# A change to a kernel

A Trainium2 kernel in raw Bass. Each change is traced through the code before it is run; then its result is given, and at the end why.

## The inputs

From the reference program:

~~~python
kernel_name = 'mk_perceiver_d4_seqx_r4_d2b91f'
~~~

The reference program's inputs, by name, type and shape:

~~~text
x: float32 [16, 64, 256]
ctx_1024: float32 [16, 256, 256]
mask_BxSxS2_ff0: float32 [16, 64, 256]
mask_BxS2_if0: int32 [16, 256]
mask_BxS2_bf0: bool [16, 256]
L0_xattn_ln_g: float32 [256]
L0_xattn_ln_b: float32 [256]
L0_xattn_cln_g: float32 [256]
L0_xattn_cln_b: float32 [256]
L0_xattn_Wq: float32 [256, 1024]
L0_xattn_Wkv: float32 [256, 128]
L0_xattn_Wout: float32 [1024, 256]
L0_xattn_W1: float32 [256, 2048]
L0_xattn_W2: float32 [1024, 256]
L0_attn_w_qkv: float32 [768, 256]
L0_attn_w_fc: float32 [256, 256]
L0_attn_b_fc: float32 [256]
L0_attn_gamma: float32 [256]
L0_attn_beta: float32 [256]
L0_ffn_gate_w: float32 [256, 8]
L0_ffn_c_fc: float32 [8, 256, 1024]
L0_ffn_fc_bias: float32 [8, 1, 1024]
L0_ffn_c_proj: float32 [8, 1024, 256]
L0_ffn_proj_bias: float32 [8, 1, 256]
L1_xattn_W: float32 [256, 256]
L1_xattn_b: float32 [256]
L1_attn_wq: float32 [256, 256]
L1_attn_wk_a: float32 [64, 256]
L1_attn_wk_b: float32 [256, 64]
L1_attn_wv_a: float32 [64, 256]
L1_attn_wv_b: float32 [256, 64]
L1_attn_wo: float32 [256, 256]
L1_ffn_ln1_w: float32 [256]
L1_ffn_ln1_b: float32 [256]
L1_ffn_w1: float32 [1024, 256]
L1_ffn_b1: float32 [1024]
L1_ffn_ln2_w: float32 [1024]
L1_ffn_ln2_b: float32 [1024]
L1_ffn_w2: float32 [256, 1024]
L1_ffn_b2: float32 [256]
L2_xattn_Wq: float32 [256, 256]
L2_xattn_bq: float32 [256]
L2_xattn_Wk: float32 [256, 256]
L2_xattn_bk: float32 [256]
L2_xattn_Wv: float32 [256, 256]
L2_xattn_bv: float32 [256]
L2_xattn_Wo: float32 [256, 256]
L2_xattn_bo: float32 [256]
L2_attn_k: float32 [2048, 256]
L2_attn_v: float32 [2048, 256]
L2_ffn_Wg: float32 [8, 256]
L2_ffn_W1: float32 [8, 256, 1024]
L2_ffn_b1: float32 [8, 1024]
L2_ffn_W2: float32 [8, 1024, 256]
L2_ffn_b2: float32 [8, 256]
L3_xattn_Wq: float32 [256, 64]
L3_xattn_bq: float32 [64]
L3_xattn_Wo: float32 [64, 256]
L3_xattn_bo: float32 [256]
L3_attn_Wi: float32 [256, 64]
L3_attn_bi: float32 [64]
L3_attn_conv_w: float32 [5, 64]
L3_attn_conv_b: float32 [64]
L3_attn_Wp: float32 [64, 64]
L3_attn_bp: float32 [64]
L3_attn_Wh: float32 [64, 3]
L3_attn_bh: float32 [3]
L3_attn_Wq: float32 [64, 64]
L3_attn_bq: float32 [64]
L3_attn_Wk: float32 [64, 64]
L3_attn_bk: float32 [64]
L3_attn_Wv: float32 [64, 64]
L3_attn_bv: float32 [64]
L3_attn_W1: float32 [256, 64]
L3_attn_b1: float32 [64]
L3_attn_W2: float32 [64, 64]
L3_attn_b2: float32 [64]
L3_attn_Wo: float32 [64, 256]
L3_attn_bo: float32 [256]
L3_ffn_Wg: float32 [8, 256]
L3_ffn_W1: float32 [8, 256, 1024]
L3_ffn_b1: float32 [8, 1024]
L3_ffn_W2: float32 [8, 1024, 256]
L3_ffn_b2: float32 [8, 256]
~~~

## The kernel

This version passes the check below. Parts that the changes do not touch are left out, as marked.

~~~python
from contextlib import ExitStack
from itertools import zip_longest
import concourse.bass as bass
from concourse import mybir
ALU = mybir.AluOpType
ACT = mybir.ActivationFunctionType
F32 = mybir.dt.float32
BF16 = mybir.dt.bfloat16
I32 = mybir.dt.int32
U32 = mybir.dt.uint32
AX = mybir.AxisListType.X
P = 128
BATCH, SEQ, KEYS, D = 16, 64, 256, 256
TOKENS = BATCH * SEQ
# ... lines 15 to 20 stand in the diff
HALF = 512
STATE, KSIZE, CHUNK = 64, 5, 16
EXPERT_ROW = 2 * DC * HID + HB + D
# ... lines 24 to 32 left out
CONSTS = [
# ... lines 34 to 46 left out
PARAMS_B = [
# ... lines 48 to 53 left out
PARAMS_E = [
# ... lines 55 to 73 left out
    return sum(length(s) for _, _, s in params)
def view(region, at, shape, parts=P):
# ... lines 76 to 81 left out
def views(region, params):
    at, out = 0, {}
    for name, parts, shape in params:
# ... lines 85 to 89 left out
        self.region, self.at = region, 0
# ... lines 91 to 96 left out
    for _ in zip_longest(*programs):
        pass
class Chain:
    def __init__(self, eng, sem):
        self.eng, self.sem, self.n = eng, sem, 0
    def go(self, ins):
        ins.then_inc(self.sem, 1)
        self.n += 1
    def settle(self):
        self.eng.wait_ge(self.sem, self.n)
# ... lines 107 to 109 left out
    def step(self, ins):
        self.go(ins)
        yield
        self.settle()
class Signals:
    def __init__(self, nc, ctx, count):
        self.free = [ctx.enter_context(nc.semaphore(f"signal{n}")) for n in range(count)]
# ... lines 117 to 127 left out
def build(nc, ctx, dram, out):
    def sb(name, shape, dt=F32):
        return ctx.enter_context(nc.sbuf_tensor(name, shape, dt))
    X = sb("X", [P, TILES, D])
    XNT_ALL = sb("XNT_all", [P, DC, TOKENS])
    CONST = sb("constants", [P, width(CONSTS)])
    PARAM = sb("params", [P, max(width(PARAMS_A), width(PARAMS_B) + width(PARAMS_E))])
# ... lines 135 to 137 left out
    REGION = sb("work", [P, 21600])
# ... lines 139 to 144 left out
    PS = ctx.enter_context(nc.psum_tensor("PS", [P, 4096], F32))
    K = views(CONST, CONSTS)
# ... lines 147 to 149 left out
    S = Signals(nc, ctx, 132)
    PARAMS_LOADED = ctx.enter_context(nc.semaphore("params_loaded"))
    A_LOADED = [ctx.enter_context(nc.semaphore(f"params_a_loaded{n}")) for n in range(2)]
    SCATTERED = ctx.enter_context(nc.semaphore("scattered"))
    FETCHED_Y = [ctx.enter_context(nc.semaphore(f"fetched{n}")) for n in range(2 * TILES)]
    SLOTS_CLEARED = ctx.enter_context(nc.semaphore("slots_cleared"))
    slots_in = nc.dram_tensor("slots_in", (SLOTS + 2 * TOKENS, D), F32).ap()
    slots_out = nc.dram_tensor("slots_out", (SLOTS + 3 * P, D), F32).ap()
    class Lane:
        def __init__(self, n):
            self.n = n
            at = 2048 * n
            self.psS, self.psA, self.psO = PS[:, at:at + 1024], PS[:, at + 1024:at + 1536], PS[:, at + 1536:at + 2048]
            self.stats = sb(f"bn_stats{n}", [P, 4, 2, 6])
# ... lines 164 to 169 stand in the diff
    LANES = [Lane(0), Lane(1)]
    def end():
        nc.all_engine_barrier(sems_to_clear=S.all)
# ... lines 173 to 180 left out
        for _ in range(3):
# ... lines 182 to 185 left out
        for j, src in enumerate(sources):
# ... lines 187 to 200 left out
    def affine_norm(L, c, sources, g, b, twice=False):
        n = len(sources)
        yield from statistics(L, c, [src for src, _ in sources])
# ... lines 204 to 210 left out
        for j, (src, dst) in enumerate(sources):
# ... lines 212 to 214 left out
        for j, (_, dst) in enumerate(sources):
# ... lines 216 to 218 left out
    def product(out_, lhsT, rhs, n, first=True, last_=True):
        for i in range(n):
            last = nc.tensor.matmul(out_, lhsT(i), rhs(i), start=(first and i == 0), stop=(last_ and i == n - 1))
        return last
# ... lines 223 to 228 left out
    def transpose_x_scalar(L, act, tag):
        yield
        act.wait_ge(L.S(tag + " turned"), 1)
        nc.scalar.copy(L.XNT.rearrange("p c t -> p (c t)"), L.psA[:, 0:D]).then_inc(L.S(tag + " xnT"), 1)
# ... lines 233 to 246 stand in the diff
            last.then_inc(L.S(tag + " scores"), 1)
        yield
        for name, count in ready:
            pe.wait_ge(L.S(name), count)
        scores(0)
        for u, (b, pairs) in enumerate(todo):
            if u and between:
                yield from between(u)
# ... lines 255 to 261 stand in the diff
            last.then_inc(L.S(tag + " probs turned"), 1)
            yield
            pe.wait_ge(L.S(tag + " probsT"), u + 1)
            for n, p in enumerate(pairs):
                for s in range(2):
                    at = column(p, s)
                    last = product(
                        L.psO[64 * b:64 * b + 64, at:at + dv],
# ... lines 270 to 276 stand in the diff
        def masked_maximum(u):
            yield
            dve.wait_ge(L.S(tag + " scores"), u + 1)
            src = half(L.psS, u, n * nk).rearrange("p (h k) -> p h k", k=nk)
            if mask is not None:
                sm = half(L.SM, u, n * nk).rearrange("p (h k) -> p h k", k=nk)
# ... lines 283 to 290 stand in the diff
            dve.wait_ge(L.S(tag + " exp"), (u + 1) * n)
            c.do(nc.vector.reciprocal(of_unit(L.recs, u), of_unit(L.sums, u)))
            pr = half(L.PR, u, n * nk).rearrange("p (h k) -> p h k", k=nk)
            nc.vector.tensor_tensor(pr, pr, of_unit(L.recs, u).unsqueeze(2).broadcast_to([P, n, nk]), ALU.mult)\
# ... lines 295 to 301 stand in the diff
        src = L.psS if mask is None else L.SM
# ... lines 303 to 310 stand in the diff
        yield from exps(0)
        for u in range(len(todo)):
            yield
            act.wait_ge(L.S(tag + " probs turned"), u + 1)
            m = n * (nk // kc) * P
            nc.scalar.copy(half(L.PT, u, m)[0:kc, :], half(L.psS, u, m)[0:kc, :]).then_inc(L.S(tag + " probsT"), 1)
            if u + 1 < len(todo):
                yield from exps(u + 1)
            if after:
                yield from after(u)
    def project_tensor(L, pe, tag, weight):
        yield
        pe.wait_ge(L.S(tag + " o"), 1)
        for i in range(DC):
            last = nc.tensor.transpose(L.psS[:, i * P:(i + 1) * P], L.OO[:, i * P:(i + 1) * P], ident)
        last.then_inc(L.S(tag + " o turned"), 1)
        yield
# ... lines 328 to 337 stand in the diff
    def residual(L, dve, c, tag, bias):
        yield
        dve.wait_ge(L.S(tag + " y"), 1)
        yield from c.step(nc.vector.tensor_tensor(L.XT, L.XT, L.psA[:, 0:D], ALU.add))
        if bias is not None:
            yield from c.step(nc.vector.tensor_tensor(L.XT, L.XT, bias, ALU.add))
    def tell(L, name):
        nc.vector.tensor_copy(L.one[7][:], L.mv[:, 0, 0:1]).then_inc(L.S(name), 1)
# ... lines 346 to 350 left out
    def to_experts_vector(L, dve, c, t):
# ... lines 352 to 356 left out
        yield from c.step(nc.vector.tensor_copy(XNT_ALL[:, :, bass.ds(t * P, P)], L.psA[:, 0:D].rearrange("p (c t) -> p c t", t=P)))
    def head_queries(L, c, src, tag):
# ... lines 359 to 378 stand in the diff
            def _(sp):
                for L in LANES:
                    load(L, sp, 2 * i + L.n)
            @block.vector
            def _(dve):
                in_turn(*(vector(L, dve, Chain(dve, L.S("vector")), 2 * i + L.n) for L in LANES))
            @block.scalar
            def _(act):
                in_turn(*(scalar(L, act) for L in LANES))
            @block.tensor
            def _(pe):
                in_turn(*(tensor(L, pe) for L in LANES))
        end()
    with nc.Block(no_gpsimd_drain=True) as block:
        @block.sync
        def _(sp):
            sp.dma_start(X[:], dram["x"]).then_inc(S("loaded"), 16)
            sp.dma_start(CONST[:], dram["consts"]).then_inc(S("loaded"), 16)
            for n, (at, end_) in enumerate(((0, FIRST_OF_A), (FIRST_OF_A, width(PARAMS_A)))):
                sp.dma_start(PARAM[:, at:end_], dram["params_a"][:, at:end_]).then_inc(A_LOADED[n], 16)
            sp.wait_ge(S("loaded"), 32)
            sp.wait_ge(S("zeros"), 1)
            zeros = W1Q[:].rearrange("p a b -> p (a b)").bitcast(F32)
            for at in range(0, SLOTS, CLEARING):
                n = min(P, (SLOTS - at) // 4)
                sp.dma_start(slots_in[at:at + 4 * n, :].rearrange("(p a) d -> p (a d)", a=4), zeros[0:n, :])\
                    .then_inc(SLOTS_CLEARED, 16)
        @block.vector
        def _(dve):
            nc.vector.memset(W1Q[:], 0.0).then_inc(S("zeros"), 1)
    end()
    A = views(PARAM, PARAMS_A)
    work = Work(REGION)
    for L in LANES:
        L.XT, L.XN, L.XNT = work(D), work(D), work(DC, P)
        L.SM, L.PR, L.PT = work(1024), work(1024), work(1024)
        L.OO, L.OT = work(512), work(512)
        L.CTX, L.CTXT = work(4, D), work(DC, 512)
        L.KT, L.V, L.QT = work(512), work(4, 64), work(2, 8, SEQ)
        L.MASK = work(2, KEYS)
        L.HH, L.HHT = work(1024), L.CTX.rearrange("p j d -> p (j d)")
        L.V256 = L.HHT[:, 0:D]
        L.QK = L.HH[:, 0:512].rearrange("p (c t) -> p c t", t=P)
    def a_load(L, sp, t):
        sp.dma_start(L.CTX.rearrange("p j d -> p (j d)"), stacked("ctx", t)).then_inc(L.S("ctx"), 16)
        sp.dma_start(L.MASK.rearrange("p b k -> p (b k)"), stacked("mask_f", t)).then_inc(L.S("mask"), 16)
    def a_vector(L, dve, c, t):
# ... lines 426 to 429 left out
        dve.wait_ge(L.S("ctx"), 16)
# ... lines 431 to 440 left out
        dve.wait_ge(L.S("mask"), 16)
# ... lines 442 to 446 left out
        nc.vector.tensor_copy(L.V256, L.psO[:, 0:D]).then_inc(L.S("l0a values"), 1)
# ... lines 448 to 456 left out
        dve.wait_ge(L.S("l0a value sums"), 1)
        nc.vector.tensor_scalar(L.OO[:, 0:D], L.psO[:, 0:D], L.one[4][:], None, ALU.mult).then_inc(L.S("l0a o"), 1)
# ... lines 459 to 466 left out
    def a_scalar(L, act):
# ... lines 468 to 472 left out
        for h in range(2):
            yield
            act.wait_ge(L.S("hidden"), h + 1)
            nc.scalar.activation(L.OO, L.psS[:, 512:1024], ACT.Tanh, scale=0.5).then_inc(L.S("tanh"), 1)
        yield
        act.wait_ge(L.S("ctx turned"), 1)
        nc.scalar.copy(L.CTXT.rearrange("p c t -> p (c t)"), L.psS).then_inc(L.S("ctxT"), 1)
        yield
        act.wait_ge(L.S("l0x kv"), 1)
        nc.scalar.copy(L.KT, L.psA).then_inc(L.S("l0x kvs"), 1)
        nc.scalar.copy(L.V.rearrange("p j d -> p (j d)"), L.psO[:, 0:256]).then_inc(L.S("l0x kvs"), 1)
        yield
        act.wait_ge(L.S("hidden turned"), 1)
        nc.scalar.copy(L.HHT, L.psS).then_inc(L.S("hiddenT"), 1)
        def evict(u):
            if u % 4 == 3:
                yield
                act.wait_ge(L.S("l0x mixed"), u + 1)
                nc.scalar.copy(L.OO, L.psO).then_inc(L.S("l0x o"), 1)
                yield
                act.wait_ge(L.S("l0x o turned"), u // 4 + 1)
                nc.scalar.copy(L.OT, L.psS[:, 512:1024]).then_inc(L.S("l0x oT"), 1)
# ... lines 495 to 509 left out
    def a_tensor(L, pe):
# ... lines 511 to 550 left out
        def query(b, p):
# ... lines 552 to 601 left out
    def experts(layer, turn, capacity, softmax_first, next_params, side=None, store_output=False):
        size = capacity or FREE_BLOCK
        blocks = EXPERTS if capacity else FREE_BLOCKS
        parts = [(u * P, min(P, size - u * P)) for u in range(-(-size // P))]
        passes = (blocks - 1) // 2
        side = side or NoSideWork()
        work = Work(REGION)
# ... lines 609 to 637 left out
        with nc.Block(no_gpsimd_drain=True) as block:
            @block.sync
            def _(sp):
                sp.dma_start(GATE_W[:], dram[layer + "_gate_w"]).then_inc(S("gate_w"), 16)
                side.load(aside)
                if capacity:
                    sp.dma_start(WEIGHTS[0], dram[layer + "_experts"][0:P, :]).then_inc(S("weights"), 16)
                else:
                    sp.wait_ge(S("slots"), 1)
                    expert = sp.value_load(EXPERT_OF_BLOCK[0:1, 0:1], min_val=0, max_val=EXPERTS - 1)
                    sp.dma_start(WEIGHTS[0], stacked(layer + "_experts", expert)).then_inc(S("weights"), 16)
                for name, at, params in next_params:
                    sp.dma_start(PARAM[:, at:at + width(params)], dram[name]).then_inc(PARAMS_LOADED, 16)
                sp.wait_ge(SCATTERED, 16 * 2 * TILES * turn)
                for u, (at, n) in enumerate(parts):
                    sp.dma_start(ROWS[0][0:n, u, :], slots_in[at:at + n, :]).then_inc(S("rows"), 16)
                sp.wait_ge(S("rows"), 16 * len(parts))
                sp.wait_ge(S("weights"), 16)
            @block.gpsimd
            def _(pool):
                pool.wait_ge(SLOTS_CLEARED, 16 * CLEARINGS)
                pool.wait_ge(S("slots"), 1)
                for n in range(2 * TILES):
                    nc.gpsimd.indirect_dma_start(slots_in[:, :], bass.IndirectOffsetOnAxis(ap=SLOT_TO[:, n:n + 1], axis=0),
                                                 XN_ALL[:, n % TILES, :], None).then_inc(SCATTERED, 16)
            @block.tensor
            def _(pe):
                pe.wait_ge(S("gate_w"), 16)
                for t in range(TILES):
                    last = product(PS[:, t * EXPERTS:(t + 1) * EXPERTS], lambda i: XNT_ALL[:, i, t * P:(t + 1) * P],
                                   lambda i: GATE_W[:, i * EXPERTS:(i + 1) * EXPERTS], DC)
                last.then_inc(S("logits"), 1)
                pe.wait_ge(S("choices"), 1)
                nc.tensor.matmul(PS[:, 2048:2176], K["tri"], CHOICE.rearrange("p n e -> p (n e)"),
                                 start=True, stop=True)
                nc.tensor.matmul(PS[:, 2560:2688], K["ones"], CHOICE.rearrange("p n e -> p (n e)"),
                                 start=True, stop=True).then_inc(S("counts"), 1)
                side.sizes_tensor(pe)
                pe.wait_ge(S("rows"), 16 * len(parts))
                turn_slots(ROWS[0])
            @block.scalar
            def _(act):
                act.wait_ge(S("to exp"), 1)
                if softmax_first:
                    nc.scalar.activation(VALUES, VALUES, ACT.Exp).then_inc(S("exp"), 1)
                else:
                    nc.scalar.activation(A8, A8, ACT.Exp).then_inc(S("exp"), 1)
            @block.vector
            def _(dve):
# ... lines 687 to 769 left out
        def some_blocks(i, count, more):
            ahead = [1] * (count == 2) + [0] * more
            with nc.Block(no_gpsimd_drain=True) as block:
                @block.sync
                def _(sp):
# ... lines 775 to 801 left out
                def _(pe):
                    for m in range(count):
                        if m:
                            pe.wait_ge(S("weights"), 16)
                            pe.wait_ge(S("slots here"), DC)
                        for j in range(HB):
                            n = m * HB + j
                            if n >= 4:
                                pe.wait_ge(S("gelu"), n - 3)
                            product(PS[:, n % 4 * 512:n % 4 * 512 + size], lambda q: W1[m][:, q, j * P:(j + 1) * P],
                                    lambda q: SLOTS_T[m][:, q, :], DC).then_inc(S("up"), 1)
                        if m < len(ahead):
                            pe.wait_ge(S(f"rows {ahead[m]}"), 16 * len(parts))
                            if m:
                                pe.wait_ge(S("slots here"), DC)
                            turn_slots(ROWS[ahead[m]])
                        pe.wait_ge(S("gelu"), (m + 1) * HB)
                        for u, (at, n) in enumerate(parts):
                            k = m * len(parts) + u
                            if k >= 2:
                                pe.wait_ge(S("y"), k - 1)
                            product(DOWN[k % 2][0:n, :], lambda q: HT[:, q, at:at + n], lambda q: W2[m][:, q, :], HB)\
                                .then_inc(S("down"), 1)
                @block.scalar
                def _(act):
                    for m in range(count):
                        if m:
                            act.wait_ge(S("down"), m * len(parts))
                        for j in range(HB):
                            n = m * HB + j
                            act.wait_ge(S("up"), n + 1)
                            nc.scalar.activation(HT[:, j, :], PS[:, n % 4 * 512:n % 4 * 512 + size],
                                                 ACT.Gelu, bias=B1[m][:, j:j + 1]).then_inc(S("gelu"), 1)
                @block.vector
                def _(dve):
                    if ahead and not capacity:
                        nc.vector.tensor_copy(EXPERT_AHEAD[:, 0:len(ahead)], EXPERT_OF_BLOCK[:, bass.ds(2 * i + 1, len(ahead))])\
                            .then_inc(S("experts ahead"), 1)
                    for m in range(count):
                        if m < len(ahead):
                            keep_slots(dve, m, ahead[m])
                        for u, (at, n) in enumerate(parts):
                            k = m * len(parts) + u
                            dve.wait_ge(S("down"), k + 1)
                            if m and not u:
                                dve.wait_ge(S("y stored"), 32 * len(parts))
                            nc.vector.tensor_tensor(Y[m][0:n, u, :], DOWN[k % 2][0:n, :], B2[m][0:n, :], ALU.add)\
                                .then_inc(S("y"), 1)
# ... lines 850 to 854 left out
        with nc.Block(no_gpsimd_drain=True) as block:
            @block.gpsimd
            def _(pool):
                for n in by_tile:
                    nc.gpsimd.indirect_dma_start(FETCHED[:, n, :], None, slots_out[0:(blocks + 1) * size, :],
                                                 bass.IndirectOffsetOnAxis(ap=SLOT_FROM[:, n:n + 1], axis=0))\
                        .then_inc(FETCHED_Y[n], 16)
            @block.tensor
            def _(pe):
                side.rotate_tensor(pe)
            @block.vector
            def _(dve):
                side.rotate_vector(dve, Chain(dve, S("vector")))
                for m, n in enumerate(by_tile):
                    dve.wait_ge(FETCHED_Y[n], 16 * turn)
                    if n >= TILES:
                        dve.wait_ge(S("weighted"), m)
                    nc.vector.scalar_tensor_tensor(X[:, n % TILES, :], FETCHED[:, n, :], WEIGHT[:, n:n + 1],
                                                   X[:, n % TILES, :], ALU.mult, ALU.add).then_inc(S("weighted"), 1)
            if store_output:
                @block.sync
                def _(sp):
                    for t in range(TILES):
                        sp.wait_ge(S("weighted"), 2 * t + 2)
                        sp.dma_start(out[:, t, :], X[:, t, :]).then_inc(S("stored"), 16)
                    sp.wait_ge(S("stored"), 16 * TILES)
        end()
    B = views(PARAM, PARAMS_B)
    WKB = sb("l1a_wkb_rotated", [64, D])
    class BesideL0Experts(NoSideWork):
# ... lines 885 to 887 left out
        def sizes_tensor(self, pe):
            pe.wait_ge(S("abs"), 2)
            nc.tensor.matmul(PS[:, 3072:3074], K["ones"], ABS[:], start=True, stop=True).then_inc(S("abs sums"), 1)
# ... lines 891 to 908 left out
                    nc.tensor.matmul(PS[:, m * D + j * P:m * D + (j + 1) * P], B["l1a_wq"][:, j, m * P:(m + 1) * P],
                                     K["rope"][:, j, :], start=True, stop=True)
# ... lines 911 to 915 left out
            c.go(nc.vector.tensor_copy(B["l1a_wq"].rearrange("p c n -> p (c n)"), PS[:, 0:2 * D]))
# ... lines 917 to 919 left out
    work = Work(REGION)
    for L in LANES:
        L.XT, L.XN, L.XNT = work(D), work(D), work(DC, P)
        L.SM, L.PR, L.PT = work(1024), work(1024), work(1024)
# ... lines 924 to 930 stand in the diff
        L.Q1T, L.Q2T = L.OT[:, 128:256].bitcast(BF16), L.OT.bitcast(BF16)
        L.psA16 = L.psA.bitcast(BF16)
    def quantize(L, dve, c, x, q, back, scale, tag=None):
# ... lines 934 to 950 left out
    def b_load(L, sp, t):
        sp.dma_start(L.RAW_I, stacked("mask_i", t)).then_inc(L.S("mask"), 16)
        sp.dma_start(L.CTXT64.rearrange("p c t -> p (c t)"), stacked("ctxT64", t)).then_inc(L.S("ctxT"), 16)
        sp.dma_start(L.V64.rearrange("p b d -> p (b d)"), dram["ctx64"][bass.ds(t * SEQ, SEQ), :])\
            .then_inc(L.S("ctx64"), 16)
    def b_vector(L, dve, c, t):
# ... lines 957 to 959 left out
        dve.wait_ge(L.S("mask"), 16)
        yield from c.step(nc.vector.tensor_scalar(L.CAUSAL.rearrange("p b k -> p (b k)"), L.RAW_I, 1.0, FAR, ALU.is_equal, ALU.mult))
        yield from c.step(nc.vector.tensor_tensor(L.CAUSAL, L.CAUSAL, K["causal"].unsqueeze(1).broadcast_to([P, 2, SEQ]), ALU.add))
# ... lines 963 to 975 stand in the diff
        tell(L, "l1f q1")
        yield
        dve.wait_ge(L.S("l1f up"), 1)
        nc.vector.scalar_tensor_tensor(L.SM, L.psS, L.one[4][:], B["l1f_b1"], ALU.mult, ALU.add)\
# ... lines 980 to 983 left out
        yield from quantize(L, dve, c, L.PR, L.Q2, L.one[5][:], WSCALE[:, 1:2], "l1f q2")
        yield
        dve.wait_ge(L.S("l1f y"), 1)
        yield from c.step(nc.vector.scalar_tensor_tensor(L.XT, L.psO[:, 0:D], L.one[5][:], L.XT, ALU.mult, ALU.add))
# ... lines 988 to 995 stand in the diff
        nc.scalar.copy(L.KA.rearrange("p c t -> p (c t)"), L.psO[0:64, 0:256]).then_inc(L.S("l1a latents"), 1)
# ... lines 997 to 1005 stand in the diff
        yield
        act.wait_ge(L.S("l1f hidden"), 1)
        nc.scalar.activation(L.PR, L.SM, ACT.Gelu).then_inc(L.S("l1f gelu"), 1)
        yield
        act.wait_ge(L.S("l1f q2 to scale"), 1)
        nc.scalar.activation(L.PR, L.PR, ACT.Identity, bias=K["round"][:, 0:1], scale=L.one[3][:])\
# ... lines 1012 to 1014 left out
        nc.scalar.activation(L.Q2, L.PR, ACT.Identity, bias=K["round"][:, 1:2]).then_inc(L.S("l1f q2"), 1)
        yield
        act.wait_ge(L.S("l1f q2 turned"), 1)
# ... lines 1018 to 1027 stand in the diff
        pe.wait_ge(L.S("l1a xnT"), 1)
        for j in range(DC):
            last = product(L.psS[:, j * P:(j + 1) * P], lambda i: B["l1a_wq"][:, i, j * P:(j + 1) * P],
                           lambda i: L.XNT[:, i, :], DC)
        last.then_inc(L.S("l1a q"), 1)
        for j, w in enumerate(("l1a_wka", "l1a_wva")):
            last = product(L.psO[0:64, j * P:(j + 1) * P], lambda i: B[w][:, i, :], lambda i: L.XNT[:, i, :], DC)
        last.then_inc(L.S("l1a latent"), 1)
        yield
        pe.wait_ge(L.S("l1a latents"), 1)
        for j in range(DC):
            nc.tensor.matmul(L.psS[:, 512 + j * P:512 + (j + 1) * P], WKB[:, j * P:(j + 1) * P], L.KA[:, 0, :],
                             start=True, stop=True)
        for b in range(2):
# ... lines 1042 to 1050 stand in the diff
        for i in range(DC):
            last = nc.tensor.transpose(L.psA16[:, i * P:(i + 1) * P], L.Q1[:, i * P:(i + 1) * P], IDB[:])
        last.then_inc(L.S("l1f q1 turned"), 1)
# ... lines 1054 to 1070 left out
    E = views(PARAM[:, width(PARAMS_B):], PARAMS_E)
    E.update(views(PARAM, PARAMS_E_LATE))
    work = Work(REGION)
    for L in LANES:
        L.XT, L.XN, L.XNT = work(D), work(D), work(DC, P)
# ... lines 1076 to 1082 stand in the diff
    with nc.Block(no_gpsimd_drain=True) as block:
        @block.sync
# ... lines 1085 to 1090 stand in the diff
        sp.dma_start(L.RAW_B, stacked("mask_b", t)).then_inc(L.S("mask"), 16)
    def e_vector(L, dve, c, t):
        yield from fetch_tile(L, c, t)
        yield from normed(L, c, "l2x")
        yield
        dve.wait_ge(L.S("mask"), 16)
        yield from c.step(nc.vector.tensor_scalar(L.KEYMASK.rearrange("p b k -> p (b k)"), L.RAW_B, -1e9, None, ALU.mult))
# ... lines 1098 to 1110 stand in the diff
        dve.wait_ge(L.S("l2a squares"), 3)
        yield from c.step(nc.vector.tensor_tensor(L.one[0][:], L.one[1][:], L.one[2][:], ALU.add))
        yield from c.step(nc.vector.tensor_tensor(L.one[0][:], L.one[0][:], L.one[3][:], ALU.add))
# ... lines 1114 to 1118 left out
    def e_scalar(L, act):
        yield
        act.wait_ge(L.S("l2x k"), 1)
        for i in range(DC):
            nc.scalar.activation(L.KT[:, i, :], L.psS[:, i * 512:(i + 1) * 512], ACT.Identity,
                                 bias=E["l2x_bk"][:, i:i + 1]).then_inc(L.S("l2x ks"), 1)
        yield from transpose_x_scalar(L, act, "l2x")
        yield
        act.wait_ge(L.S("l2x q"), 1)
# ... lines 1128 to 1135 stand in the diff
        nc.scalar.activation(L.PT, L.psS, ACT.Square, accum_out=L.one[1][:]).then_inc(L.S("l2a squares"), 1)
        nc.scalar.activation(L.SM[:, 0:512], L.psA, ACT.Square, accum_out=L.one[2][:]).then_inc(L.S("l2a squares"), 1)
        nc.scalar.activation(L.SM[:, 512:1024], L.psO, ACT.Square, accum_out=L.one[3][:])\
# ... lines 1139 to 1141 left out
        nc.scalar.activation(L.PR, L.psS, ACT.Gelu, scale=L.one[4][:]).then_inc(L.S("l2a gelu"), 1)
        nc.scalar.activation(L.SM[:, 0:512], L.psA, ACT.Gelu, scale=L.one[4][:]).then_inc(L.S("l2a gelu"), 1)
        nc.scalar.activation(L.SM[:, 512:1024], L.psO, ACT.Gelu, scale=L.one[4][:]).then_inc(L.S("l2a gelu"), 1)
        for h in range(2):
            yield
            act.wait_ge(L.S("l2a gelu turned"), h + 1)
            if h:
                act.wait_ge(L.S("l2a half"), 1)
            nc.scalar.copy(L.PT, L.psS).then_inc(L.S("l2a gT"), 1)
    def e_tensor(L, pe):
        pe.wait_ge(L.S("ctxT"), 16)
# ... lines 1153 to 1155 left out
        last.then_inc(L.S("l2x k"), 1)
        for j in range(4):
            ps = (L.psA, L.psO)[j // 2]
            last = product(ps[:, j % 2 * D:(j % 2 + 1) * D], lambda i: L.CTXT[:, i, j * P:(j + 1) * P],
# ... lines 1160 to 1166 stand in the diff
        pe.wait_ge(L.S("l2x ks"), 2)
        for j in range(DC):
            last = product(L.psS[:, j * P:(j + 1) * P], lambda i: E["l2x_wq"][:, i, j * P:(j + 1) * P],
# ... lines 1170 to 1178 stand in the diff
        pe.wait_ge(L.S("l2a xnT"), 1)
        for j, ps in enumerate((L.psS[:, 0:512], L.psS[:, 512:1024], L.psA, L.psO)):
            last = product(ps, lambda i: L.XNT[:, i, :], lambda i: E["l2a_k"][:, i, j * 512:(j + 1) * 512], DC)
# ... lines 1182 to 1184 left out
        for h, g in enumerate((L.PR, L.SM)):
# ... lines 1186 to 1192 left out
            last.then_inc(L.S("l2a y" if h else "l2a half"), 1)
# ... lines 1194 to 1198 left out
    work = Work(REGION)
    for L in LANES:
        L.XT, L.XN, L.XNT = work(D), work(D), work(DC, P)
        L.PR, L.PT = work(KEYS), work(KEYS)
        L.OO, L.OT = work(64), work(P, parts=64)
        L.CTXT, L.KT, L.V = work(DC, 512), work(512, parts=64), work(4, 64)
        L.QT = work(P, parts=64)
        L.H, L.QKT, L.MIXED = work(P, parts=64), work(2, P, parts=64), work(2, SEQ, parts=64)
        L.POOLED, L.POOLED_T = work(8, parts=64), work(8, CHUNK, parts=64)
        L.VB, L.PICKED, L.ACTIVE, L.GATED = work(2, SEQ, parts=64), work(P, parts=64), work(P, parts=64), work(P, parts=64)
        L.DELTA, L.PICKS_T, L.HALF_BH = work(P, parts=64), work(P, parts=64), work(1, parts=64)
        L.SCORES, L.REST, L.WEIGHT, L.TOP8 = work(SEQ), work(SEQ), work(SEQ), work(8)
    def c_load(L, sp, t):
        sp.dma_start(L.CTXT.rearrange("p c t -> p (c t)"), stacked("ctxT", t)).then_inc(L.S("ctxT"), 16)
    def c_vector(L, dve, c, t):
# ... lines 1214 to 1219 left out
        nc.vector.tensor_tensor(L.V, L.psS[:, 0:256].rearrange("p (j d) -> p j d", d=64),
                                C["l3x_bq"].unsqueeze(1).broadcast_to([P, 4, 64]), ALU.add)\
            .then_inc(L.S("l3x vs"), 1)
# ... lines 1223 to 1229 left out
        nc.vector.tensor_scalar(L.PR, L.PR, one[3][:], None, ALU.mult).then_inc(L.S("l3x probs"), 1)
        yield from residual(L, dve, c, "l3x", C["l3x_bo"])
        yield from normed(L, c, "l3a")
        for step in range(2):
# ... lines 1234 to 1254 left out
            dve.wait_ge(L.S("l3a pool product"), step + 1)
# ... lines 1256 to 1279 left out
    def c_scalar(L, act):
        yield
        act.wait_ge(L.S("l3x k"), 1)
        nc.scalar.activation(L.KT, L.psA[0:64, :], ACT.Identity, bias=C["l3x_bqc"]).then_inc(L.S("l3x ks"), 1)
# ... lines 1284 to 1286 left out
        nc.scalar.activation(L.QT, L.psO[0:64, 0:P], ACT.Identity, bias=C["l3x_bqc"]).then_inc(L.S("l3x qT"), 1)
# ... lines 1288 to 1292 left out
        act.wait_ge(L.S("l3x probs turned"), 1)
        nc.scalar.copy(L.PT, L.psA[:, 0:2 * P]).then_inc(L.S("l3x probsT"), 1)
        yield
        act.wait_ge(L.S("l3x mixed"), 1)
        nc.scalar.copy(L.OO, L.psO[:, 0:64]).then_inc(L.S("l3x o"), 1)
# ... lines 1298 to 1304 left out
        for step in range(2):
# ... lines 1306 to 1324 left out
    def c_tensor(L, pe):
# ... lines 1326 to 1368 left out
        for step in range(2):
# ... lines 1370 to 1400 left out
            last.then_inc(L.S("l3a summed"), 1)
            yield
            pe.wait_ge(L.S("l3a picked"), step + 1)
            parts = [L.H, L.MIXED.rearrange("p b s -> p (b s)"), L.POOLED_T.rearrange("p g s -> p (g s)"), L.PICKED]
# ... lines 1405 to 1412 left out
        nc.tensor.matmul(L.psA[:, 0:D], L.H, C["l3a_wo"], start=True, stop=True).then_inc(L.S("l3a y"), 1)
        yield from transpose_x_tensor(L, pe, "router")
    with nc.Block(no_gpsimd_drain=True) as block:
        @block.sync
        def _(sp):
            sp.wait_ge(PARAMS_LOADED, 48)
# ... lines 1419 to 1422 left out
def kernel(**inputs):
# ... lines 1424 to 1492 left out
    def pack(params, given):
        parts = []
# ... lines 1495 to 1500 left out
    def experts(w1, b1, w2, b2):
        parts = [w1.reshape(EXPERTS, DC, P, HID).transpose(0, 2, 1, 3), w2.reshape(EXPERTS, HB, P, D).transpose(0, 2, 1, 3),
# ... lines 1503 to 1505 left out
    ctx = f["ctx_1024"]
# ... lines 1507 to 1509 left out
    arrays = {
        "x": f["x"].reshape(TILES, P, D).transpose(1, 0, 2),
        "consts": pack(CONSTS, consts), "params_a": pack(PARAMS_A, params_a), "params_b": pack(PARAMS_B, params_b),
# ... lines 1513 to 1519 stand in the diff
        "mask_i": np.broadcast_to(mask_i, (TILES, P, 2, SEQ)),
        "mask_b": np.broadcast_to(mask_b, (TILES, P, 2, KEYS)),
        "l0f_gate_w": rows(f0["gate_w"]).reshape(P, -1), "l2f_gate_w": rows(f2["Wg"].T).reshape(P, -1),
# ... lines 1523 to 1538 left out
~~~

## The check

Each version is built for the chip and then run in the instruction-level simulator with its race detector on. The run must end, and the outputs must be finite and agree with the reference within bounds. A version can fail by a data race, a semaphore race, a deadlock, NaN or inf, wrong values, a read of memory that it has not written, or a refusal by the build. The simulator fills memory that was never written with NaN and refuses most reads of bytes that still belong to an earlier tile.

## Change 1, to the kernel above

~~~diff
--- before.py
+++ after.py
@@ -15,6 +15,7 @@
 TILES = TOKENS // P
 DC = D // P
 HEADS, DH = 16, 16
+DV = DH + 1
 PAIRS = HEADS // 2
 EXPERTS, HID = 8, 1024
 HB = HID // P
@@ -164,6 +165,7 @@
             self.mv = sb(f"mean_var{n}", [P, 4, 2])
             self.var, self.rstd, self.tmp = (sb(f"{x}{n}", [P, 4]) for x in ("var", "rstd", "newton"))
             self.maxes, self.sums, self.recs = (sb(f"{x}{n}", [P, PAIRS]) for x in ("maxes", "sums", "recs"))
+            self.head_recs = sb(f"head_recs{n}", [P, HEADS])
             self.one = [sb(f"scalar{n}_{m}", [P, 1]) for m in range(8)]
         def S(self, name):
             return S(f"lane {self.n}: {name}")
@@ -233,14 +235,19 @@
     def units(nk):
         n = min(4, 512 // nk)
         return [(b, range(g, g + n)) for four in range(0, PAIRS, 4) for b in range(2) for g in range(four, four + 4, n)]
+    def exps_of(nk):
+        return 1 if nk == SEQ else min(4, 512 // nk)
     def half(region, u, n):
         return region[:, u % 2 * 512:u % 2 * 512 + n]
-    def attention_tensor(L, pe, tag, nk, dv, query, key, value, column, ready, between=None):
+    def attention_tensor(L, pe, tag, nk, dv, query, key, value, column, ready, between=None, summed=False):
         kc = min(nk, P)
         nkc = nk // kc
         todo = units(nk)
+        signals = 1 if not summed else exps_of(nk)
         def scores(u):
             b, pairs = todo[u]
+            if summed:
+                pe.wait_ge(L.S(tag + " queries"), u * 4 // len(todo) + 1)
             for n, p in enumerate(pairs):
                 last = nc.tensor.matmul(half(L.psS, u, 512)[:, n * nk:(n + 1) * nk], query(b, p), key(b, p),
                                         start=True, stop=True)
@@ -255,7 +262,7 @@
             if u + 1 < len(todo):
                 scores(u + 1)
             yield
-            pe.wait_ge(L.S(tag + " probs"), u + 1)
+            pe.wait_ge(L.S(tag + " probs"), (u + 1) * signals)
             for i in range(len(pairs) * nkc):
                 last = nc.tensor.transpose(half(L.psS, u, 512)[0:kc, i * P:(i + 1) * P],
                                            half(L.PR, u, 512)[:, i * kc:(i + 1) * kc], ident)
@@ -270,7 +277,7 @@
                         lambda c: half(L.PT, u, 512)[0:kc, (n * nkc + c) * P + 64 * s:(n * nkc + c) * P + 64 * s + 64],
                         lambda c: value(b, c, p, s), nkc)
             last.then_inc(L.S(tag + " mixed"), 1)
-    def attention_vector(L, dve, c, tag, nk, mask):
+    def attention_vector(L, dve, c, tag, nk, mask, summed=False):
         todo = units(nk)
         n = len(todo[0][1])
         of_unit = lambda x, u: x[:, u % 2 * 4:u % 2 * 4 + n]
@@ -283,8 +290,17 @@
                 c.do(nc.vector.tensor_tensor(sm, src, mask(todo[u][0]).unsqueeze(1).broadcast_to([P, n, nk]), ALU.add))
                 src = sm
             c.do(nc.vector.tensor_reduce(of_unit(L.maxes, u), src, AX, ALU.max))
+            if summed and exps_of(nk) == 1:
+                nc.vector.tensor_tensor(half(L.SM, u, n * nk).rearrange("p (h k) -> p h k", k=nk), src,
+                                        of_unit(L.maxes, u).unsqueeze(2).broadcast_to([P, n, nk]), ALU.subtract)\
+                    .then_inc(L.S(tag + " max"), 1)
+                return
             nc.vector.tensor_scalar(of_unit(L.maxes, u), of_unit(L.maxes, u), -1.0, None, ALU.mult)\
                 .then_inc(L.S(tag + " max"), 1)
+        if summed:
+            for u in range(len(todo)):
+                yield from masked_maximum(u)
+            return
         yield from masked_maximum(0)
         for u in range(len(todo)):
             yield
@@ -295,7 +311,7 @@
                 .then_inc(L.S(tag + " probs"), 1)
             if u + 1 < len(todo):
                 yield from masked_maximum(u + 1)
-    def attention_scalar(L, act, tag, nk, mask, after=None):
+    def attention_scalar(L, act, tag, nk, mask, after=None, summed=False):
         kc = min(nk, P)
         todo = units(nk)
         n = len(todo[0][1])
@@ -303,8 +319,17 @@
         def exps(u):
             yield
             act.wait_ge(L.S(tag + " max"), u + 1)
+            if summed and exps_of(nk) == 1:
+                nc.scalar.activation(half(L.PR, u, n * nk), half(L.SM, u, n * nk), ACT.Exp)\
+                    .then_inc(L.S(tag + " probs"), 1)
+                return
             for p in range(n):
                 at = u % 2 * 4 + p
+                if summed:
+                    nc.scalar.activation(half(L.PR, u, 512)[:, p * nk:(p + 1) * nk],
+                                         half(src, u, 512)[:, p * nk:(p + 1) * nk],
+                                         ACT.Exp, bias=L.maxes[:, at:at + 1]).then_inc(L.S(tag + " probs"), 1)
+                    continue
                 nc.scalar.activation(half(L.PR, u, 512)[:, p * nk:(p + 1) * nk], half(src, u, 512)[:, p * nk:(p + 1) * nk],
                                      ACT.Exp, bias=L.maxes[:, at:at + 1], accum_out=L.sums[:, at:at + 1])\
                     .then_inc(L.S(tag + " exp"), 1)
@@ -328,10 +353,15 @@
         pe.wait_ge(L.S(tag + " oT"), 1)
         product(L.psA[:, 0:D], lambda i: L.OT[:, i * P:(i + 1) * P], lambda i: weight[:, i, :], DC)\
             .then_inc(L.S(tag + " y"), 1)
-    def project_scalar(L, act, tag, count):
-        yield
-        act.wait_ge(L.S(tag + " mixed"), count)
-        nc.scalar.copy(L.OO[:, 0:D], L.psO[:, 0:D]).then_inc(L.S(tag + " o"), 1)
+    def divide_mix(L, dve, c, tag, nk):
+        mixes = L.psO[:, 0:HEADS * DV].rearrange("p (h d) -> p h d", d=DV)
+        yield
+        dve.wait_ge(L.S(tag + " mixed"), len(units(nk)))
+        yield from c.step(nc.vector.reciprocal(L.head_recs[:].unsqueeze(2), mixes[:, :, DH:DV]))
+        nc.vector.tensor_tensor(L.OO[:, 0:D].rearrange("p (h d) -> p h d", d=DH), mixes[:, :, 0:DH],
+                                L.head_recs[:].unsqueeze(2).broadcast_to([P, HEADS, DH]), ALU.mult)\
+            .then_inc(L.S(tag + " o"), 1)
+    def project_scalar(L, act, tag):
         yield
         act.wait_ge(L.S(tag + " o turned"), 1)
         nc.scalar.copy(L.OT[:, 0:D], L.psS[:, 0:D]).then_inc(L.S(tag + " oT"), 1)
@@ -359,20 +389,19 @@
         for blk in range(DC):
             for b in range(2):
                 at = 8 * (2 * blk + b)
-                c.go(nc.vector.tensor_tensor(
+                nc.vector.tensor_tensor(
                     L.QBD[:, at:at + 8, :],
                     src[:, blk, 64 * b:64 * b + 64].unsqueeze(1).broadcast_to([P, 8, SEQ]),
-                    K["headmask"].unsqueeze(2).broadcast_to([P, 8, SEQ]), ALU.mult))
-        yield
-        c.settle()
-        tell(L, tag + " queries")
+                    K["headmask"].unsqueeze(2).broadcast_to([P, 8, SEQ]), ALU.mult)\
+                    .then_inc(L.S(tag + " queries"), 1)
+            yield
     def masked_query(L):
         def query(b, p):
             at = 8 * (2 * (p // 4) + b) + 2 * (p % 4)
             return L.QBD[:, at:at + 2, :].rearrange("p h t -> p (h t)")
         return query
-    def column16(p, s):
-        return (2 * p + s) * DH
+    def column17(p, s):
+        return (2 * p + s) * DV
     def lanes_block(i, load, vector, scalar, tensor):
         with nc.Block(no_gpsimd_drain=True) as block:
             @block.sync
@@ -924,7 +953,7 @@
         L.OO, L.OT = work(512), work(512)
         L.QBD = work(32, SEQ)
         L.CTXT64, L.KT = work(DC, 2 * SEQ), work(DC, P)
-        L.V64, L.KA = work(2, D, parts=64), work(2, P, parts=64)
+        L.V64, L.KA = work(2, HEADS * DV, parts=64), work(2, P, parts=64)
         L.CAUSAL = work(2, SEQ)
         L.RAW_I = work(2 * SEQ).bitcast(I32)
         L.Q1, L.Q2 = L.OT[:, 0:128].bitcast(BF16), L.OO.bitcast(BF16)
@@ -963,13 +992,15 @@
         yield
         dve.wait_ge(L.S("l1x turned"), 1)
         yield from head_queries(L, c, L.psA[:, 0:D].rearrange("p (c t) -> p c t", t=P), "l1x")
-        yield from attention_vector(L, dve, c, "l1x", SEQ, lambda b: L.CAUSAL[:, b, :])
+        yield from attention_vector(L, dve, c, "l1x", SEQ, lambda b: L.CAUSAL[:, b, :], summed=True)
+        yield from divide_mix(L, dve, c, "l1x", SEQ)
         yield from residual(L, dve, c, "l1x", B["l1x_b"])
         yield from normed(L, c, "l1a")
         yield
         dve.wait_ge(L.S("l1a q"), 1)
         yield from head_queries(L, c, L.psS[:, 0:D].rearrange("p (c t) -> p c t", t=P), "l1a")
-        yield from attention_vector(L, dve, c, "l1a", SEQ, None)
+        yield from attention_vector(L, dve, c, "l1a", SEQ, None, summed=True)
+        yield from divide_mix(L, dve, c, "l1a", SEQ)
         yield from residual(L, dve, c, "l1a", None)
         yield from affine_norm(L, c, [(L.XT, L.XN)], B["l1f_ln1_w"], B["l1f_ln1_b"], twice=True)
         yield from quantize(L, dve, c, L.XN, L.Q1, L.one[4][:], WSCALE[:, 0:1])
@@ -988,8 +1019,8 @@
         yield from c.step(nc.vector.tensor_tensor(L.XT, L.XT, B["l1f_b2"], ALU.add))
         yield from c.step(nc.vector.tensor_copy(X[:, bass.ds(t, 1), :], L.XT.unsqueeze(1)))
     def b_scalar(L, act):
-        yield from attention_scalar(L, act, "l1x", SEQ, True)
-        yield from project_scalar(L, act, "l1x", len(units(SEQ)))
+        yield from attention_scalar(L, act, "l1x", SEQ, True, summed=True)
+        yield from project_scalar(L, act, "l1x")
         yield from transpose_x_scalar(L, act, "l1a")
         yield
         act.wait_ge(L.S("l1a latent"), 1)
@@ -997,9 +1028,10 @@
         yield
         act.wait_ge(L.S("l1a kv"), 1)
         nc.scalar.copy(L.KT.rearrange("p c t -> p (c t)"), L.psS[:, 512:768]).then_inc(L.S("l1a kvs"), 1)
-        nc.scalar.copy(L.V64.rearrange("p b d -> p (b d)"), L.psA[0:64, :]).then_inc(L.S("l1a kvs"), 1)
-        yield from attention_scalar(L, act, "l1a", SEQ, None)
-        yield from project_scalar(L, act, "l1a", len(units(SEQ)))
+        nc.scalar.copy(L.V64.rearrange("p b (h d) -> p (b h) d", d=DV)[:, :, 0:DH],
+                       L.psA[0:64, :].rearrange("p (h d) -> p h d", d=DH)).then_inc(L.S("l1a kvs"), 1)
+        yield from attention_scalar(L, act, "l1a", SEQ, None, summed=True)
+        yield from project_scalar(L, act, "l1a")
         yield
         act.wait_ge(L.S("l1f q1 turned"), 1)
         nc.scalar.copy(L.Q1T, L.psA16[:, 0:256]).then_inc(L.S("l1f q1T"), 1)
@@ -1018,10 +1050,10 @@
         nc.scalar.copy(L.Q2T, L.psA16).then_inc(L.S("l1f q2T"), 1)
     def b_tensor(L, pe):
         yield from transpose_x_tensor(L, pe, "l1x")
-        value = lambda b, c, p, s: L.V64[:, b, column16(p, s):column16(p, s) + DH]
-        yield from attention_tensor(L, pe, "l1x", SEQ, DH, masked_query(L),
-                                    lambda b, p: L.CTXT64[:, p // 4, SEQ * b:SEQ * (b + 1)], value, column16,
-                                    [("ctxT", 16), ("ctx64", 16), ("l1x queries", 1)])
+        value = lambda b, c, p, s: L.V64[:, b, column17(p, s):column17(p, s) + DV]
+        yield from attention_tensor(L, pe, "l1x", SEQ, DV, masked_query(L),
+                                    lambda b, p: L.CTXT64[:, p // 4, SEQ * b:SEQ * (b + 1)], value, column17,
+                                    [("ctxT", 16), ("ctx64", 16)], summed=True)
         yield from project_tensor(L, pe, "l1x", B["l1x_w"])
         yield from transpose_x_tensor(L, pe, "l1a")
         yield
@@ -1042,9 +1074,9 @@
             last = nc.tensor.matmul(L.psA[0:64, D * b:D * (b + 1)], L.KA[:, 1, SEQ * b:SEQ * (b + 1)], B["l1a_wvb"],
                                     start=True, stop=True)
         last.then_inc(L.S("l1a kv"), 1)
-        yield from attention_tensor(L, pe, "l1a", SEQ, DH, masked_query(L),
-                                    lambda b, p: L.KT[:, p // 4, SEQ * b:SEQ * (b + 1)], value, column16,
-                                    [("l1a kvs", 2), ("l1a queries", 1)])
+        yield from attention_tensor(L, pe, "l1a", SEQ, DV, masked_query(L),
+                                    lambda b, p: L.KT[:, p // 4, SEQ * b:SEQ * (b + 1)], value, column17,
+                                    [("l1a kvs", 2)], summed=True)
         yield from project_tensor(L, pe, "l1a", B["l1a_wo"])
         yield
         pe.wait_ge(L.S("l1f q1"), 1)
@@ -1076,7 +1108,7 @@
         L.SM, L.PR, L.PT = work(1024), work(1024), work(1024)
         L.OO, L.OT = work(D), work(D)
         L.QBD = work(32, SEQ)
-        L.CTXT, L.KT, L.V = work(DC, 512), work(DC, 512), work(4, D)
+        L.CTXT, L.KT, L.V = work(DC, 512), work(DC, 512), work(4, HEADS * DV)
         L.QF = work(DC, P)
         L.KEYMASK = work(2, KEYS)
         L.RAW_B = work(2 * KEYS // 4).bitcast(dram["mask_b"].dtype)
@@ -1085,6 +1117,10 @@
         def _(sp):
             sp.dma_start(PARAM[:, 0:width(PARAMS_E_LATE)], dram["params_e_late"]).then_inc(S("late params"), 16)
             sp.wait_ge(S("late params"), 16)
+        @block.vector
+        def _(dve):
+            for L in LANES:
+                nc.vector.memset(L.V, 1.0)
     end()
     def e_load(L, sp, t):
         sp.dma_start(L.CTXT.rearrange("p c t -> p (c t)"), stacked("ctxT", t)).then_inc(L.S("ctxT"), 16)
@@ -1098,13 +1134,16 @@
         yield
         dve.wait_ge(L.S("l2x v"), 1)
         for j, ps in enumerate((L.psA, L.psO)):
-            nc.vector.tensor_tensor(L.V[:, 2 * j:2 * j + 2, :], ps.rearrange("p (j d) -> p j d", d=D),
-                                    E["l2x_bv"].unsqueeze(1).broadcast_to([P, 2, D]), ALU.add)\
-                .then_inc(L.S("l2x vs"), 1)
+            for b in range(2):
+                nc.vector.tensor_tensor(
+                    L.V[:, 2 * j + b, :].rearrange("p (h d) -> p h d", d=DV)[:, :, 0:DH],
+                    ps[:, b * D:(b + 1) * D].rearrange("p (h d) -> p h d", d=DH),
+                    E["l2x_bv"].rearrange("p (h d) -> p h d", d=DH), ALU.add).then_inc(L.S("l2x vs"), 1)
         yield
         dve.wait_ge(L.S("l2x qT"), 2)
         yield from head_queries(L, c, L.QF, "l2x")
-        yield from attention_vector(L, dve, c, "l2x", KEYS, lambda b: L.KEYMASK[:, b, :])
+        yield from attention_vector(L, dve, c, "l2x", KEYS, lambda b: L.KEYMASK[:, b, :], summed=True)
+        yield from divide_mix(L, dve, c, "l2x", KEYS)
         yield from residual(L, dve, c, "l2x", E["l2x_bo"])
         yield from normed(L, c, "l2a")
         yield
@@ -1128,8 +1167,8 @@
         for i in range(DC):
             nc.scalar.activation(L.QF[:, i, :], L.psS[:, i * P:(i + 1) * P], ACT.Identity,
                                  bias=E["l2x_bq"][:, i:i + 1]).then_inc(L.S("l2x qT"), 1)
-        yield from attention_scalar(L, act, "l2x", KEYS, True)
-        yield from project_scalar(L, act, "l2x", len(units(KEYS)))
+        yield from attention_scalar(L, act, "l2x", KEYS, True, summed=True)
+        yield from project_scalar(L, act, "l2x")
         yield from transpose_x_scalar(L, act, "l2a")
         yield
         act.wait_ge(L.S("l2a scores"), 1)
@@ -1160,7 +1199,7 @@
                            lambda i: E["l2x_wv"][:, i, :], DC)
         last.then_inc(L.S("l2x v"), 1)
         yield
-        pe.wait_ge(L.S("l2x vs"), 2)
+        pe.wait_ge(L.S("l2x vs"), 4)
         yield from transpose_x_tensor(L, pe, "l2x")
         yield
         pe.wait_ge(L.S("l2x xnT"), 1)
@@ -1170,9 +1209,9 @@
                            lambda i: L.XNT[:, i, :], DC)
         last.then_inc(L.S("l2x q"), 1)
         yield from attention_tensor(
-            L, pe, "l2x", KEYS, DH, masked_query(L), lambda b, p: L.KT[:, p // 4, KEYS * b:KEYS * (b + 1)],
-            lambda b, c, p, s: L.V[:, 2 * b + c, column16(p, s):column16(p, s) + DH], column16,
-            [("l2x queries", 1)])
+            L, pe, "l2x", KEYS, DV, masked_query(L), lambda b, p: L.KT[:, p // 4, KEYS * b:KEYS * (b + 1)],
+            lambda b, c, p, s: L.V[:, 2 * b + c, column17(p, s):column17(p, s) + DV], column17,
+            [], summed=True)
         yield from project_tensor(L, pe, "l2x", E["l2x_wo"])
         yield from transpose_x_tensor(L, pe, "l2a")
         yield
@@ -1513,7 +1552,8 @@
         "params_e": pack(PARAMS_E, params_e), "params_e_late": pack(PARAMS_E_LATE, params_e),
         "params_c": pack(PARAMS_C, params_c), "bitnet": pack(BITNET, bitnet),
         "ctx": ctx.reshape(TILES, 4, P, D).transpose(0, 2, 1, 3),
-        "ctx64": ctx[:, :SEQ].reshape(TILES, 2, SEQ, D).transpose(0, 2, 1, 3),
+        "ctx64": np.concatenate([ctx[:, :SEQ].reshape(TILES, 2, SEQ, HEADS, DH),
+                                 np.ones((TILES, 2, SEQ, HEADS, 1), np.float32)], 4).transpose(0, 2, 1, 3, 4),
         "ctxT64": ctx[:, :SEQ].reshape(TILES, 2 * SEQ, DC, P).transpose(0, 3, 2, 1),
         "ctxT": ctx.reshape(TILES, 512, DC, P).transpose(0, 3, 2, 1),
         "mask_f": np.concatenate([mask_f, mask_f], 1),
~~~

### Trace

1. Hunks in order.
 - `DV = DH + 1` = 17.
 - `head_recs`: [P, 16] F32 per lane, 64 bytes a partition.
 - `exps_of(nk)`: 1 for nk 64, 2 for nk 256. `attention_tensor` gains `summed`, waiting on `queries` in `scores` and on `(u + 1) * signals` of `probs`.
 - `attention_vector`: for nk 64 subtracts the maximum into `L.SM`; no reciprocal loop.
 - `attention_scalar`: `ACT.Exp` signals `probs` directly.
 - `divide_mix` on the vector engine replaces the `psO` to `OO` copy of `project_scalar`.
 - `head_queries`: four increments of `queries`, one per product, instead of one `tell` after `c.settle()`.
 - `V64` becomes (2, 272), `L.V` becomes (4, 272), both with ones columns; `ctx64` gains ones on the host; `L.V` gets a memset.
 - l1x, l1a, l2x call sites: `column17`, `summed=True`, no `queries` entry in `ready`; `vs` count 2 to 4.

2. Do the query counts match the slices? `units(64)` has n = 4: (b0, 0-3), (b1, 0-3), (b0, 4-7), (b1, 4-7). The wait `u * 4 // len(todo) + 1` gives 1, 2, 3, 4. `query` reads `at = 8 * (2 * (p // 4) + b)` = 0, 8, 16, 24, and `head_queries` writes 0, 8, 16, 24 in that order. `units(256)` has n = 2 and eight units; u = 0..7 waits for 1,1,2,2,3,3,4,4, with slices 0,0,8,8,16,16,24,24. QBD itself is covered by these waits.

3. Do the `probs` counts match? For nk 64, one `ACT.Exp` per unit gives u + 1, against `signals` 1. For nk 256, two activations per unit; after u = 0 the count is 2, after u = 3 it is 8, after u = 7 it is 16, against (u + 1) * 2. `vs` is 2 x 2 = 4 and the wait is 4. Counts close.

4. The vector loop no longer waits on exps. Can `masked_maximum(u + 2)` overwrite `SM` or `maxes` of the same half while the activation of u reads it? It waits `scores` u + 3. `scores(u + 2)` is issued in trip u + 1, and trip u contains `pe.wait_ge(L.S(tag + " probs"), (u + 1) * signals)` before that. So exps of u have completed. Likewise trip u waits `probsT` u + 1 before `scores(u + 2)` overwrites that half of `psS`. `PR` of u + 2 is written after the scalar engine waited `probs turned` u + 2. This closes.

5. The ones columns. In l1x the DMA of `ctx64` fills all 544 words of `V64`, ones included, waited by `("ctx64", 16)`. In l1a the copy writes only `[:, :, 0:DH]`, so column 16 of each head keeps 1.0. The l1x mixes have ended before that copy, through `mixed`, `o`, `y` and the residual. In l2x the `memset(L.V, 1.0)` stands in a block followed by `end()`, a barrier, and later writes cover `0:DH` only. The lines that flatten the now five-dimensional `ctx64` array are left out; nothing is concluded from them.

6. Legality and room. `psO` holds 16 x 17 = 272 fp32 columns, within one 512-column bank. For l2x the two matmuls of one head's column group run back to back with `start` on the first, so no other group opens between them. `divide_mix` has one PSUM input per instruction, and `c.step` settles the reciprocal before the multiply reads `head_recs`. Region for l2x per lane: 768 + 3072 + 512 + 2048 + 1024 + 1024 + 1088 + 256 + 512 + 128 = 10432 words; two lanes take 20864 of 21600. This closes.

7. The removed block in `head_queries` was `c.settle()` plus `tell(L, tag + " queries")`. That wait protected more than QBD: it also said that all four reads of `src` were over. Which memory is `src` at each site, and who writes it next?
 - l1x: `L.psA[:, 0:D]`. Scores go to `psS`. `psA` is next written by `project_tensor`, after all four mixes, which need `queries` 4. Closed.
 - l2x: `L.QF`, SBUF, in work memory of its own. The `psS` copy behind it is finished: the vector engine waited `l2x qT` 2 before the first product. Closed.
 - l1a: `L.psS[:, 0:D]`. This is PSUM that `scores` writes.

8. The l1a case, run by hand. PE writes the projected query into `psS` columns 0..255 and increments `l1a q`. The vector engine waits `l1a q` 1 and issues four products:
 - (blk 0, b 0) reads columns 0..63, `queries` becomes 1;
 - (blk 0, b 1) reads 64..127, 2;
 - (blk 1, b 0) reads 128..191, 3;
 - (blk 1, b 1) reads 192..255, 4.
 PE then enters `attention_tensor` with `[("l1a kvs", 2)]` and calls `scores(0)`, which waits `queries` 1. It writes `half(L.psS, 0, 512)[:, n * 64:(n + 1) * 64]` for n = 0..3, that is columns 0..255 on all 128 partitions. Those are exactly the bytes that products 2, 3 and 4 still have to read.

9. Does another wait order these? `l1a kvs` 2 comes from two scalar copies, which wait `l1a kv`, which PE raises after `l1a latents`, a scalar copy of `psO`. None of that chain waits on a vector product after `l1a q`. `queries` 1 comes from the first product alone. Hence products 2 to 4 and the matmuls of `scores(0)` have no order between them. The vector program also yields after blk 0, so lane 1's instructions and its wait can stand between products 2 and 3.

10. What do the two accesses share? For lane 0 `psS[:, 0:512]` is one 2 KiB bank; lane 1 has the same at column 2048. The Trainium skill's PSUM page states that a TensorE write and a VectorE read in one bank and quadrant at once raise a collision and that software must guard by bank. Even without simultaneity, a late product would read scores in place of queries. A longer `kvs` chain may make the order benign in time, but no semaphore makes it certain.

11. Could the same slip appear at `scores(1)`? It writes columns 512..767 of `psS`, the other bank, whose `KT` source was read before `l1a kvs` 2. That one closes.

12. Weighing. The counts, buffer halves, ones columns and room close. The fault is in l1a: the per-slice `queries` signal releases `scores(0)` onto `psS` columns 0..255 while three vector reads of the same columns are unordered with it. The forecast is that the race detector reports a PSUM data race there, on the missing order itself; wrong values would only follow if the timing let the matmuls land first.

Verdict before the run: it fails with a data race (chance of passing: 5 in 100).

### Result

The version failed with a data race.

~~~text
PsumBankConflict: PSUM bank conflict (core 0): PE WRITE(PS) and the earlier DVE READ(PS) both use PSUM bank 0, partitions 0-31, and nothing orders them: the earlier instruction is DVE instruction #1586 and engine PE is only synchronized with DVE instructions through #1581.
Prior Instruction I-2745 : DVE TensorTensor out=[dt.float32@work_set+6400:[[21600, 128], [1, 512]]] in=[dt.float32@PS_set+192:[[4096, 128], [0, 8], [1, 64]], dt.float32@constants_set+512:[[945, 128], [1, 8], [0, 64]]] op=AluOpType.mult  update:S[signal27]++1
Current Instruction I-3380 :  PE Matmult wait:S[signal27]>=1 out=[dt.float32@PS_set:[[4096, 128], [1, 64]]] in=[dt.float32@work_set+7168:[[21600, 128], [1, 64]], dt.float32@work_set+4864:[[21600, 128], [1, 128]]] start_tensor_calc=True stop_tensor_calc=True tile_size=(128, 128) tile_position=(0, 0) 
~~~

## Trying a fix

Steps 8 and 9 found it: DVE #1586 (I-2745) reads `PS` from column 192, the fourth l1a product, while PE I-3380 waits only for `signal27` 1, reaching DVE #1581. The l1a `ready` list must require all four `queries`.

~~~diff
--- before.py
+++ after.py
@@ -1077,5 +1077,5 @@
         yield from attention_tensor(L, pe, "l1a", SEQ, DV, masked_query(L),
                                     lambda b, p: L.KT[:, p // 4, SEQ * b:SEQ * (b + 1)], value, column17,
-                                    [("l1a kvs", 2)], summed=True)
+                                    [("l1a kvs", 2), ("l1a queries", 4)], summed=True)
         yield from project_tensor(L, pe, "l1a", B["l1a_wo"])
         yield
~~~

Count 4 arrives only after the last read of `psS`, so `scores(0)` is ordered after every product. The products wait on no score, and lane 1's `l1a q` precedes lane 0's new wait on PE, so no deadlock should arise. l1x and l2x keep their per-slice waits, their sources lying elsewhere. The remaining risk is a later fault in l2x, such as the unsignalled `memset` of `L.V`, which relies on the block end. Chance of passing: 84 in 100.

The patched version passed the check.

The check confirms the order for this program; the patched version was not run on a chip. The patch cures the fault: `scores(0)` writes all four source slices, so it needs count 4 there. It gives up the overlap of l1a scores with later query products, and makes l1a's own per-slice waits redundant. Another place is the source: an SBUF copy, like `L.QF` in l2x, would leave those waits usable (not run).

## Why change 1 failed

The rule, from the message and the Trainium skill's PSUM page, is that two engines in one bank and quadrant need an order. Before the change, `c.settle()` ahead of `tell`, with `("l1a queries", 1)` in `ready`, gave it. By that page, accesses that overlap in time raise `PSUM_COLLISION`, and the colliding read mostly gets wrong data (not run).

The trace in hindsight. The verdict before the run was right. Steps 7 to 10 decided it.
Step 8 is false where it says that columns 0..255 are "exactly the bytes that products 2, 3 and 4 still have to read". Those products read 64..255; 0..63 belong to product 1. The reported matmul writes columns 0..63 alone, so its conflict with the fourth product is the shared bank, which step 10 supplies. The "only" of step 12 is too narrow for a chip: by the PSUM page, a read that overlaps the write in time can get wrong data too.
The message bears out step 9: the `l1a kvs` chain gives no order. Step 5 left the flattening of `ctx64` open; the patched version, which keeps that host change, passed. No second fault showed.

To carry over. When one completion signal is split into a signal per slice, check what else the old wait protected: the source the products read, as well as the slices they write, and for PSUM check it by bank and quadrant.
